# A change to a kernel

A Trainium2 kernel in raw Bass. Each change is traced through the code before it is run; then its result is given, and at the end why.

## The inputs

From the reference program:

~~~python
kernel_name = 'mk_adaln_d1_jaxref_r8_e7a46e'
~~~

The reference program's inputs, by name, type and shape:

~~~text
L0_attn_x: float32 [4, 512, 256]
L0_attn_wq: float32 [2048, 256]
L0_attn_wk: float32 [2048, 256]
L0_attn_wv: float32 [2048, 256]
L0_attn_wo: float32 [256, 2048]
L0_attn_q_norm_w: float32 [128]
L0_attn_k_norm_w: float32 [128]
L0_attn_rope_cos: float32 [256, 64]
L0_attn_rope_sin: float32 [256, 64]
L0_ffn_gate_weight: float32 [64, 256]
L0_ffn_Wg: float32 [64, 176, 256]
L0_ffn_Wu: float32 [64, 176, 256]
L0_ffn_Wd: float32 [64, 256, 176]
L0_ffn_Sg: float32 [352, 256]
L0_ffn_Su: float32 [352, 256]
L0_ffn_Sd: float32 [256, 352]
L0_c: float32 [4, 256]
L0_wmod: float32 [256, 1536]
~~~

## The kernel

This version passes the check below. Parts that the changes do not touch are left out, as marked.

~~~python
from contextlib import ExitStack
import concourse.bass as bass
from concourse import mybir
F32 = mybir.dt.float32
I32 = mybir.dt.int32
U32 = mybir.dt.uint32
F32R = mybir.dt.float32r
ALU = mybir.AluOpType
ACT = mybir.ActivationFunctionType
X = mybir.AxisListType.X
P = 128
B, T, D = 4, 512, 256
TT = T // P
NT = B * TT
NTOK = B * T
KC = D // P
H, DH = 16, 128
CAP = 50.0
E, M = 64, 176
MC = 88
MS = 352
K, NG, GS, TG = 6, 8, 8, 3
C = 96
MSC = [(0, 128), (128, 128), (256, 96)]
OFF = [0, 512, 1024, 896]
PW = 1536
RING = 4
XR = 8
# ... lines 29 to 37 stand in the diff
            return ctx.enter_context(nc.sbuf_tensor(name, shape, dt))
        def sem(name):
# ... lines 40 to 46 stand in the diff
        xs = sb("xs", [P, NT, D])
        rows = sb("rows", [P, B, 4, D])
        modt = sb("modt", [P, 4, B])
        w95 = sb("w95", [P, NT, E])
        ident = sb("ident", [P, P])
        neghalf = sb("neghalf", [P, 8])
        gates = sb("gates", [P, KC, E])
        wgus = sb("wgus", [P, RING, KC, 2 * M])
        wds = sb("wds", [MC, RING, 2, D])
        warena = sb("warena", [P, KC * H * 3 * DH])
        wq = warena[:].rearrange("p (k h c) -> p k h c", k=KC, h=H)
        wos = sb("wos", [P, H, D])
        arena2 = sb("arena2", [P, 8704])
# ... lines 60 to 68 left out
        xn = sb("xn", [P, TT, D])
        qt = sb("qt", [P, T])
# ... lines 71 to 76 stand in the diff
        on = part(TT * DH).rearrange("p (i d) -> p i d", i=TT)
        ot = part(T)
        yacc = part(TT * D).rearrange("p (i d) -> p i d", i=TT)
        wmods = part(KC * 6 * D).rearrange("p (k n) -> p k n", k=KC)
        scb = part(KC * B * P).rearrange("p (k b m) -> p k b m", k=KC, b=B)
        rat = [at[0] - KC * 6 * D - KC * B * P]
        def again(shape, dt=F32):
            n = 1
            for m in shape:
                n *= m
            v = arena2[:, rat[0]:rat[0] + n]
            rat[0] += n
            assert rat[0] <= 8704
            if dt != F32:
                v = v.bitcast(dt)
            if len(shape) == 2:
                return v.rearrange("p (a b) -> p a b", a=shape[0])
            if len(shape) == 3:
                return v.rearrange("p (a b c) -> p a b c", a=shape[0], b=shape[1])
            return v
        h2s = again([KC, T])
        oh = again([TT, K, E])
        sel = again([TT, E])
        cum = again([TT + 1, E])
# ... lines 101 to 108 left out
        w8 = again([TT, 8])
        ei = again([TT, 8], U32)
        eif = again([TT * K])
        slotf = again([TT * K])
        sloti = again([TT * K], I32)
        lastp = again([E])
        rmax = again([E])
# ... lines 116 to 122 stand in the diff
        rden = sb("rden", [P, TT])
        g = sb("g", [P, H])
# ... lines 125 to 133 left out
        shr = warena[:, 0:TT * D].rearrange("p (i d) -> p i d", i=TT)
        acts = warena[:, 4096:4096 + 3 * T].rearrange("p (m t) -> p m t", m=3)
        sg = warena[:, 5632:5632 + 2 * T].rearrange("p (a t) -> p a t", a=2)
# ... lines 137 to 151 stand in the diff
        act = xnf[0:C, 0:2 * M].rearrange("p (u m) -> p u m", u=2)
        actt = xnf[0:MC, 512:512 + 4 * C].rearrange("p (u m c) -> p u m c", u=2, m=2)
        orow = wos[0:C, 0:RING, :]
        accs = [warena[:, (a + 1) * NT * D:(a + 2) * NT * D].rearrange("p (i d) -> p i d", i=NT) for a in range(NACC)]
        tri = sb("tri", [P, P])
        ones = sb("ones", [P, P])
# ... lines 158 to 174 stand in the diff
        xg_in = [sem(f"xg_in{i}") for i in range(XR)]
        w_in = [sem(f"w_in{i}") for i in range(RING)]
        ys = [sem(f"ys{a}") for a in range(NACC)]
        o95s = [sem(f"o95s{i}") for i in range(RING)]
# ... lines 179 to 182 left out
        def cnt(b, n):
            return b * H + (n + 1)
# ... lines 185 to 190 left out
        def is_last(b):
            return isinstance(b, int) and b == B - 1
        def ln1(b):
            return 0 if isinstance(b, int) and b == 0 else 2 * b - 1
        def ln2(b):
# ... lines 196 to 201 stand in the diff
            xr, nf = x.rearrange("(i p) d -> p i d", p=P), 3
            sp.dma_start(xs[:, 0:TT, :], xr[:, 0:TT, :]).then_inc(s["ld_x0"], 16)
# ... lines 204 to 208 left out
            sp.dma_start(xs[:, TT:NT, :], xr[:, TT:NT, :]).then_inc(s["ld_x"], 16)
            sp.dma_start(wos[:], wo).then_inc(s["ld_wo"], 16)
            sp.dma_start(gates[:], gate).then_inc(s["ld_gate"], 16)
            for u in range(RING):
# ... lines 213 to 219 stand in the diff
                             zrow[:].unsqueeze(1).to_broadcast([P, NT, D])).then_inc(s["tables"], 16)
            h2_rows = h2_d.rearrange("(b i p) d -> p b i d", b=B, p=P)
# ... lines 222 to 270 stand in the diff
            for a in range(NACC):
                sp.wait_ge(ys[a], 16 * (E // NACC))
            for b in range(B):
                for a in range(NACC):
                    sp.dma_start(accs[a][:, b * TT:(b + 1) * TT], acc_d[a][b * T:(b + 1) * T].rearrange("(i p) d -> p i d", p=P)).then_inc(acc_in[b], 16)
            for b in range(B):
                sp.wait_ge(s["cmb"], b + 1)
                sp.dma_start(out[b * T:(b + 1) * T].rearrange("(i p) d -> p i d", p=P), xs[:, b * TT:(b + 1) * TT, :]).then_inc(s["outd"], 16)
# ... lines 279 to 281 left out
        def _(pool):
            def hold(c):
                pool.tensor_tensor(holdp[:, c:c + 1], neghalf[:, 0:1], neghalf[:, 0:1], ALU.mult)
            pool.memset(ident[:], 0.0).then_inc(s["consts"], 1)
            pool.memset(tri[:], 1.0).then_inc(s["consts"], 1)
            pool.memset(neghalf[:], -0.5).then_inc(s["consts"], 1)
            pool.wait_ge(s["consts"], 3)
            pool.affine_select(out=ident[:], in_=ident[:], compare_op=ALU.not_equal, fill=1.0, base=0,
                               pattern=[[-1, P]], channel_multiplier=1).then_inc(s["consts"], 1)
            pool.affine_select(out=tri[:], in_=tri[:], compare_op=ALU.is_gt, fill=0.0, base=0,
                               pattern=[[1, P]], channel_multiplier=-1).then_inc(s["consts"], 1)
# ... lines 293 to 300 stand in the diff
            pool.iota(iotat[:], pattern=[[P, NT]], base=0, channel_multiplier=1, allow_small_or_imprecise_dtypes=True).then_inc(s["consts"], 1)
            pool.iota(iotat1[:], pattern=[[P, NT]], base=1, channel_multiplier=1, allow_small_or_imprecise_dtypes=True).then_inc(s["consts"], 1)
            def ln_rstd(l):
                pool.wait_ge(s["aggr"], TT * (l + 1))
                hold(3)
                pool.tensor_scalar(rstd[:], mv[:, :, 1], 1e-5, None, ALU.add).then_inc(s["var_eps"], 1)
# ... lines 307 to 314 left out
            def mask(b, n):
# ... lines 316 to 318 left out
                pool.affine_select(out=d, in_=d, compare_op=ALU.is_ge, fill=0.0, base=0,
                                   pattern=[[0, 3], [1, P]], channel_multiplier=-1).then_inc(s["p_rdy"], 1)
                d = prob[:, OFF[3]:OFF[3] + P]
                pool.affine_select(out=d, in_=d, compare_op=ALU.is_ge, fill=0.0, base=0,
# ... lines 323 to 330 stand in the diff
                mask(b, p)
                if static and p == 1 and has_before(b):
                    ln_rstd(ln2(b - 1))
                if static and p == H - 4 and not is_last(b):
# ... lines 335 to 356 left out
                    period(b + 1, p)
            for p in range(SIDE, H):
# ... lines 359 to 382 stand in the diff
            act_ = nc.scalar.activation
            a.wait_ge(s["ld_c"], 16)
            act_(sc[:], cts[:], ACT.Silu).then_inc(s["silu_c"], 1)
            a.wait_ge(s["silu_c"], 1)
            a.wait_ge(s["modt_ps"], 1)
            act_(modt[:].rearrange("p j b -> p (j b)"), ps[:, 0, 0:4 * B], ACT.Tanh).then_inc(s["modt_sb"], 1)
# ... lines 389 to 403 left out
            def cap(b, n):
                for q, (j, w) in ((1, (0, 512)), (2, (1, 384)), (2, (3, 128)), (3, (2, 256))):
                    a.wait_ge(s["s_rdy"], 3 * cnt(b, n) + (q - 3))
                    act_(prob[:, OFF[j]:OFF[j] + w], sflat[:, OFF[j]:OFF[j] + w], ACT.Tanh,
                         scale=rn[:, bass.ds(head(n), 1), TT + j:TT + j + 1].squeeze(1)).then_inc(s["capped"], 1)
            def exps(b, n):
                a.wait_ge(s["capped"], 4 * cnt(b, n))
                act_(prob[:, 0:1280], prob[:, 0:1280], ACT.Exp, scale=CAP).then_inc(s["expd"], 1)
            def out_t(b, n):
                a.wait_ge(s["ot_ps"], cnt(b, n))
# ... lines 414 to 423 stand in the diff
            def period(b, p):
                static = isinstance(p, int)
# ... lines 426 to 455 left out
                for p in range(SIDE):
                    period(b + 1, p)
# ... lines 458 to 474 stand in the diff
            def e_silu(e, base):
                a.wait_ge(s["gu_ps"], base + e + 1)
                act_(gact[:, e % 2], ps[0:C, 1 + e % 2, 0:M], ACT.Silu).then_inc(s["gact_rdy"], 1)
            def e_orow(e, base):
                a.wait_ge(s["dn_ps"], base + e + 1)
                if isinstance(base, int):
                    if e >= RING:
                        a.wait_ge(ys[e % NACC], 16 * ((e - RING) // NACC + 1))
                        a.wait_ge(o95s[e % RING], 16 * (e // RING))
                else:
# ... lines 485 to 491 stand in the diff
                if not (isinstance(base, int) and base + e + 1 >= E):
# ... lines 493 to 506 stand in the diff
        @block.vector
        def _(v):
            tt, ts, cp = nc.vector.tensor_tensor, nc.vector.tensor_scalar, nc.vector.tensor_copy
# ... lines 510 to 537 left out
            def x_attended(b):
                v.wait_ge(s["y_added"], cnt(b, H - 1))
                tt(yacc, yacc, rows[:, bass.ds(b, 1), 0:1, :].squeeze(1).to_broadcast([P, TT, D]), ALU.mult).then_inc(s["x2_rdy"], 1)
                v.wait_ge(s["x2_rdy"], 2 * b + 1)
                xb = xs[:, bass.ds(b * TT, TT), :]
                tt(xb, xb, yacc, ALU.add).then_inc(s["x2_rdy"], 1)
                v.wait_ge(s["x2_rdy"], 2 * b + 2)
                hold(0)
            def h2_modulated(b):
# ... lines 547 to 553 stand in the diff
            def rows_out(b):
                v.wait_ge(s["rows_ps"], b + 1)
                bk = 4 + 2 * (b % 2)
                cp(rows[:, b], ps[:, bk:bk + 2, :].rearrange("p a (u d) -> p (a u) d", d=D)).then_inc(s["rows_sb"], 1)
# ... lines 558 to 587 left out
            def step(b, ins, wait=True):
                rt[0] += 1
                ins.then_inc(s["rt"], 1)
                if wait:
                    v.wait_ge(s["rt"], STEPS * b + rt[0])
# ... lines 593 to 601 left out
            def route_soft(b):
                rt[0] = 0
                v.wait_ge(s["logit_sb"], b + 1)
                step(b, nc.vector.tensor_reduce(mx, lg, X, ALU.max))
                tt(lg, lg, e3(mx, E), ALU.subtract).then_inc(s["soft"], 1)
            def route_groups(b):
                v.wait_ge(s["rt_exp"], b + 1)
# ... lines 609 to 614 stand in the diff
                i8b = iota8[:].unsqueeze(1).to_broadcast([P, TT, NG])
                step(b, tt(gm, i8b, e3(gif[:, :, 0], NG), ALU.is_equal))
                for k in range(1, TG):
                    step(b, tt(gm2, i8b, e3(gif[:, :, k], NG), ALU.is_equal))
                    step(b, tt(gm, gm, gm2, ALU.add))
                step(b, tt(tmp.rearrange("p i (n c) -> p (i n) c", n=NG), lg.rearrange("p i (n c) -> p (i n) c", n=NG),
                           gm.rearrange("p i n -> p (i n)").unsqueeze(2).to_broadcast([P, TT * NG, GS]), ALU.mult))
            def route_experts(b):
                max8(b, w8, ei, tmp)
                step(b, cp(eif.rearrange("p (i k) -> p i k", i=TT), ei[:, :, 0:K]))
                step(b, tt(oh.rearrange("p i k e -> p (i k) e"), iotae[:].unsqueeze(1).to_broadcast([P, TT * K, E]),
                           eif.unsqueeze(2).to_broadcast([P, TT * K, E]), ALU.is_equal))
            def route_counts(b):
                step(b, nc.vector.tensor_reduce(sel, oh.rearrange("p i k e -> p i e k"), X, ALU.add))
                step(b, cp(cum[:, 0, :], cum[:, TT, :]))
                for i in range(TT):
                    ins = tt(cum[:, i + 1, :], cum[:, i, :], sel[:, i, :], ALU.add)
                    if i < TT - 1:
                        step(b, ins)
                ins.then_inc(s["sel_rdy"], 1)
# ... lines 635 to 641 stand in the diff
                step(b, nc.vector.scalar_tensor_tensor(out=cum[:, 0:TT, :], in0=over, scalar=SKIP, in1=cum[:, 0:TT, :], op0=ALU.mult, op1=ALU.add))
                step(b, tt(oh, oh, cum[:, 0:TT, :].unsqueeze(2).to_broadcast([P, TT, K, E]), ALU.mult))
# ... lines 644 to 652 stand in the diff
                step(b, nc.vector.tensor_reduce(rmax, sel.rearrange("p i e -> p e i"), X, ALU.max))
                tt(lastp, lastp, rmax, ALU.max).then_inc(s["lastp_upd"], 1)
                v.wait_ge(s["lastp_upd"], b + 1)
                assert rt[0] == STEPS, rt[0]
            route = [route_soft, route_groups, route_experts, route_counts, route_slots, route_pairs]
# ... lines 658 to 750 left out
            y_add(B - 1, H - 1)
            x_attended(B - 1)
# ... lines 753 to 791 stand in the diff
                tt(act[:, e % 2], ps[0:C, 1 + e % 2, M:2 * M], gact[:, e % 2], ALU.mult).then_inc(s["act_rdy"], 1)
            def e_act_t(e, base):
                v.wait_ge(s["tr2_ps"], base + e + 1)
                cp(actt[:, e % 2], ps[0:MC, 3, 0:2 * C].rearrange("p (m c) -> p m c", m=2)).then_inc(s["actt_rdy"], 1)
            def e_period(e, base):
                e_mul(e, base)
                if not (isinstance(base, int) and base + e < 1):
                    e_act_t(e - 1, base)
            for e in range(2):
                e_period(e, 0)
            with v.Fori(0, (E - 2) // 2) as r:
# ... lines 803 to 809 stand in the diff
                tt(accs[0][:, sl], accs[0][:, sl], accs[1][:, sl], ALU.add).then_inc(s["cmb2"], 1)
                v.wait_ge(s["cmb2"], 3 * b + 1)
                v.wait_ge(s["cmb_ps"], b + 1)
                tt(accs[0][:, sl], ps[:, 2 * b:2 * b + 2, :].rearrange("p a (u d) -> p (a u) d", d=D), accs[0][:, sl], ALU.add).then_inc(s["cmb2"], 1)
                v.wait_ge(s["cmb2"], 3 * b + 2)
                tt(accs[0][:, sl], accs[0][:, sl], rows[:, b, 3:4, :].to_broadcast([P, TT, D]), ALU.mult).then_inc(s["cmb2"], 1)
# ... lines 816 to 818 left out
        def _(pe):
            mm = pe.matmul
            pe.wait_ge(s["ld_wmod"], 16)
            pe.wait_ge(s["silu_c"], 1)
            for j in range(4):
                for k in range(KC):
                    last = mm(ps[:, 0, j * B:(j + 1) * B], wmods[:, k, j * P:(j + 1) * P], sc[:, k, :], start=(k == 0), stop=(k == KC - 1))
            last.then_inc(s["modt_ps"], 1)
            def mod_rows(b):
                for h in range(2):
                    for k in range(KC):
# ... lines 830 to 839 stand in the diff
                if some(before):
                    pe.wait_ge(s["v_copied"], before)
# ... lines 842 to 844 left out
                pe.wait_ge(s["wl_rdy"], cnt(b, n))
                for i in range(TT):
# ... lines 847 to 850 left out
                    for k in range(KC):
                        for m, (hp, wp) in enumerate(((hth, wh), (hth, wl), (htl, wh))):
                            last = mm(ps[:, i, 0:3 * DH], hp[:, k, i * P:(i + 1) * P], wp[:, k, :],
# ... lines 854 to 880 left out
            def proj(b, n):
                pe.wait_ge(s["ot_rdy"], cnt(b, n))
                for i in range(TT):
                    last = mm(yps[:, i, :], ot[:, i * P:(i + 1) * P], wos[:, bass.ds(head(n), 1), :].squeeze(1), start=True, stop=True)
                last.then_inc(s["y_rdy"], 1)
            def pv(b, n):
# ... lines 887 to 889 left out
                for i in range(TT):
                    o = ps[:, 7, i * (DH + 1):(i + 1) * (DH + 1)] if i < 3 else ps[:, 6, 256:257 + DH]
                    for j in range(i + 1):
                        c = OFF[j] + (i - j) * P
                        last = mm(o, prob[:, c:c + P], vx[:, bass.ds((vslot(n) * TT + j) * (DH + 1), DH + 1)],
                                  start=(j == 0), stop=(j == i))
                last.then_inc(s["o_rdy"], 1)
# ... lines 897 to 916 stand in the diff
                if some(cnt(b, p - 1)):
                    o_t(b, p - 1)
                if not (is_last(b) and static and p == H - 1):
# ... lines 920 to 968 left out
            for p in range(SIDE, H):
                period(B - 1, p)
# ... lines 971 to 1012 stand in the diff
                for k in range(KC):
                    last = pe.transpose(ps[:, 0, k * C:(k + 1) * C], xg[0:C, e % XR, k * P:(k + 1) * P], ident[0:C, 0:C])
                last.then_inc(s["tr1_ps"], 1)
            def gu(e, base, use):
                pe.wait_ge(s["xgt_rdy"], base + e + 1)
                pe.wait_ge(w_in[e % RING], 32 * use)
                for k in range(KC):
                    last = mm(ps[0:C, 1 + e % 2, 0:2 * M], xgt[:, e % 2, k, :], wgus[:, e % RING, k, :], start=(k == 0), stop=(k == KC - 1))
# ... lines 1021 to 1027 left out
            def down(e, base):
                pe.wait_ge(s["actt_rdy"], base + e + 1)
                if not (isinstance(base, int) and base + e < 2):
                    pe.wait_ge(s["orow_rdy"], base + e - 1)
                for m in range(2):
                    last = mm(ps[0:C, 4 + e % 2, 0:D], actt[:, e % 2, m, :], wds[:, e % RING, m, :], start=(m == 0), stop=(m == 1))
                last.then_inc(s["dn_ps"], 1)
            def period(e, base, r):
                static = isinstance(base, int)
                if not (static and base + e + 1 >= E):
                    tr1(e + 1, base, r + 1 if e + 1 < XR else r + 2)
                gu(e, base, (XR // RING) * r + (e // RING + 1))
                if not (static and base + e < 1):
# ... lines 1041 to 1047 stand in the diff
            with pe.Fori(1, E // XR - 1) as r:
                for e in range(XR):
                    period(e, r * XR, r)
# ... lines 1051 to 1097 left out
~~~

## The check

Each version is built for the chip and then run in the instruction-level simulator with its race detector on. The run must end, and the outputs must be finite and agree with the reference within bounds. A version can fail by a data race, a semaphore race, a deadlock, NaN or inf, wrong values, a read of memory that it has not written, or a refusal by the build. The simulator fills memory that was never written with NaN and refuses most reads of bytes that still belong to an earlier tile.

## Change 1, to the kernel above

~~~diff
--- before.py
+++ after.py
@@ -29,9 +29,11 @@
 AHEAD = 7
 SIDE = 12
 STEPS = 45
+RW = 322
+TOK = D + E
 NACC = 2
 SKIP = 8192.0
-NOTOK = 4096.0
+NOTOK = 4096
 def build(nc, x, wqkv, wo, qkw, cossin, ct, wmod, gate, sgu, sd, wgu, wd, out):
     with ExitStack() as ctx:
         def sb(name, shape, dt=F32):
@@ -40,7 +42,7 @@
             return ctx.enter_context(nc.semaphore(name))
         ps = ctx.enter_context(nc.psum_tensor("ps", [P, 8, 512], F32))
         h2_d = nc.dram_tensor("h2_rows", (NTOK, D), F32, kind="Internal").ap()
-        tab_d = nc.dram_tensor("slot_table", (E * C, 2), F32, kind="Internal").ap()
+        buf_d = nc.dram_tensor("slot_rows", (E * C, RW), F32, kind="Internal").ap()
         h2t_d = nc.dram_tensor("h2_transposed", (B, P, KC * T), F32, kind="Internal").ap()
         acc_d = [nc.dram_tensor(f"acc{a}", (NTOK, D), F32, kind="Internal").ap() for a in range(NACC)]
         o95_d = nc.dram_tensor("last_rows", (E, D), F32, kind="Internal").ap()
@@ -71,6 +73,9 @@
         kt = sb("kt", [P, T])
         prob = sb("prob", [P, PW])
         vx = sb("vx", [P, 4 * TT * (DH + 1)])
+        pay = sb("pay", [P, TT, RW])
+        lrow = sb("lrow", [E, RW])
+        lidx = sb("lidx", [E, 1], I32)
         sq = part(TT * 2 * DH).rearrange("p (i c d) -> p i c d", i=TT, c=2)
         qn = part(TT * DH).rearrange("p (i d) -> p i d", i=TT)
         kr = part(TT * DH).rearrange("p (i d) -> p i d", i=TT)
@@ -116,7 +121,6 @@
         lg = again([TT, E])
         mx = again([TT])
         rs = again([TT])
-        pair = again([TT, K, 2])
         ss = sb("ss", [P, 2 * TT])
         rtmp = sb("rtmp", [P, 2 * TT])
         rn = sb("rn", [P, H, 2 * TT])
@@ -137,15 +141,10 @@
         sgus = warena[:, 6656:6656 + KC * 2 * MS].rearrange("p (k u m) -> p k u m", k=KC, u=2)
         h2t = warena[:, 8064:8064 + B * KC * T].rearrange("p (b k t) -> p b k t", b=B, k=KC)
         sds = wos[:, 8:11, :]
-        w95t = arena2[0:E, XR * D:XR * D + NTOK]
-        lastr = vx[0:E, 192:194]
-        tabs = vx[0:E, 200:392].rearrange("p (s c) -> p s c", c=2)
-        gidx = vx[0:C, 392:456].bitcast(I32)
-        sidx = vx[0:C, 456:520].bitcast(I32)
-        idf = vx[0:C, 520:584]
-        wcol = vx[0:C, 584:648]
+        w95t = warena[0:E, 1024:1024 + NTOK]
+        lastf = vx[0:E, 192:193]
         o95 = vx[0:E, 648:904]
-        xg = arena2[:, 0:XR * D].rearrange("p (u d) -> p u d", u=XR)
+        xg = arena2[:, 0:XR * RW].rearrange("p (u d) -> p u d", u=XR)
         xgt = qt[:, 0:2 * KC * C].rearrange("p (u k c) -> p u k c", u=2, k=KC)
         gact = kt[0:C, 0:2 * M].rearrange("p (u m) -> p u m", u=2)
         xnf = xn[:].rearrange("p i d -> p (i d)")
@@ -158,17 +157,16 @@
         iota8 = sb("iota8", [P, NG])
         iotae = sb("iotae", [P, E])
         iota96 = sb("iota96", [P, E])
-        iotat = sb("iotat", [P, NT])
+        iotat = sb("iotat", [P, NT], I32)
         iotat1 = sb("iotat1", [P, NT])
-        fill = sb("fill", [E, C, 2])
         zrow = sb("zrow", [P, D])
         names = """ld_x0 ld_wq0 ld_x ld_c ld_wmod ld_small ld_wqkv ld_wo ld_gate ld_sh consts fills zeros tables
             silu_c scb_rdy modt_ps rows_ps modt_sb rows_sb clamp cb_rdy g_rdy
             wh_rdy wl_rdy h_full h_high stats aggr var_eps rstd_rdy xn_rdy hmod xt_ps ht_rdy h2t_out h2_out logit_ps logit_sb
             qkv_rdy squared k_copied v_copied ss_rdy r_tmp r_rdy q_scaled qt_ps kt_ps qt_rdy kt_rdy
             s_rdy capped expd p_rdy o_rdy den_rdy o_normed ot_ps ot_rdy y_rdy y_added h2s_rdy x2_rdy
-            ones_rdy rt soft rt_exp sel_rdy pos_rdy lastp_rdy lastt_ps slot_rdy tabw tab_free last_in lastp_upd carry pos_used tabl tabr tabt tabt_sb
-            last_out w95_ps w95_sb idx_rdy sg_ps sg_act sa_rdy sdn_ps shr_rdy
+            ones_rdy lrow_rdy rt soft rt_exp sel_rdy pos_rdy lastp_rdy lastt_ps slot_rdy tabw tab_free last_in lastp_upd carry pos_used last_gat
+            last_out w95_ps w95_sb ld_sh3 sg_ps sg_act sa_rdy sdn_ps shr_rdy
             tr1_ps xgt_rdy gu_ps gact_rdy act_rdy tr2_ps actt_rdy dn_ps orow_rdy
             x_shared o95_ld cmb_ps cmb cmb2 outd""".split()
         s = {n: sem(n) for n in names}
@@ -196,6 +194,8 @@
             return 2 * B - 1 if is_last(b) else 2 * b + 2
         def vslot(n):
             return n % 4
+        def sbank(b):
+            return 6 if is_last(b) else 0
         @block.sync
         def _(sp):
             sp.dma_start(cts[:], ct).then_inc(s["ld_c"], 16)
@@ -213,7 +213,8 @@
                 sp.dma_start(wgus[:, u], wgu[u]).then_inc(w_in[u], 16)
                 sp.dma_start(wds[:, u], wd[u]).then_inc(w_in[u], 16)
             sp.wait_ge(s["fills"], 2)
-            sp.dma_start(tab_d.rearrange("(e s) c -> e (s c)", e=E), fill[:].rearrange("e s c -> e (s c)")).then_inc(s["tables"], 16)
+            sp.dma_start(buf_d.rearrange("(a p) c -> p a c", p=P),
+                         pay[:, 0, :].unsqueeze(1).to_broadcast([P, E * C // P, RW])).then_inc(s["tables"], 16)
             sp.wait_ge(s["zeros"], 1)
             for a in range(NACC):
                 sp.dma_start(acc_d[a].rearrange("(i p) d -> p i d", p=P),
@@ -222,49 +223,63 @@
             sp.sem_inc(s["tab_free"], 1)
             with sp.Fori(0, B - 1) as b:
                 sp.wait_ge(s["hmod"], 2 * b + 2)
-                sp.dma_start(h2_rows[:, bass.ds(b, 1)].squeeze(1), xn[:]).then_inc(s["h2_out"], 16)
+                sp.dma_start(h2_rows[:, bass.ds(b, 1)].squeeze(1), pay[:, :, 0:D]).then_inc(s["h2_out"], 16)
                 sp.wait_ge(s["h2s_rdy"], b + 1)
                 sp.dma_start(h2t_d[bass.ds(b, 1)].squeeze(0), h2s.rearrange("p k t -> p (k t)")).then_inc(s["h2t_out"], 16)
                 sp.wait_ge(s["tabw"], 16 * TT * K * (b + 1))
                 sp.sem_inc(s["tab_free"], 1)
+            sp.wait_ge(s["wl_rdy"], B * H)
+            sp.wait_ge(s["y_rdy"], cnt(B - 1, 11))
+            sp.wait_ge(s["h2t_out"], 16 * (B - 1))
+            sp.dma_start(sgus, sgu).then_inc(s["ld_sh"], 16)
+            sp.dma_start(h2t[:, 0:B - 1].rearrange("p b k t -> p b (k t)"), h2t_d[0:B - 1].rearrange("b p n -> p b n")).then_inc(s["ld_sh"], 16)
+            sp.dma_start(sds[:, 0:2, :], sd[0:2 * P, :].rearrange("(m p) d -> p m d", p=P)).then_inc(s["ld_sh"], 16)
+            sp.dma_start(sds[0:MS - 2 * P, 2, :], sd[2 * P:MS, :]).then_inc(s["ld_sh"], 16)
             sp.wait_ge(s["hmod"], 2 * B)
-            sp.dma_start(h2_rows[:, B - 1], xn[:]).then_inc(s["h2_out"], 16)
+            sp.dma_start(h2_rows[:, B - 1], pay[:, :, 0:D]).then_inc(s["h2_out"], 16)
             sp.wait_ge(s["h2s_rdy"], B)
             sp.dma_start(h2t_d[B - 1], h2s.rearrange("p k t -> p (k t)")).then_inc(s["h2t_out"], 16)
-            sp.wait_ge(s["logit_ps"], B)
             sp.wait_ge(s["h2t_out"], 16 * B)
-            sp.dma_start(h2t.rearrange("p b k t -> p b (k t)"), h2t_d.rearrange("b p n -> p b n")).then_inc(s["ld_sh"], 16)
-            sp.dma_start(sgus, sgu).then_inc(s["ld_sh"], 16)
-            sp.dma_start(sds[:, 0:2, :], sd[0:2 * P, :].rearrange("(m p) d -> p m d", p=P)).then_inc(s["ld_sh"], 16)
-            sp.dma_start(sds[0:MS - 2 * P, 2, :], sd[2 * P:MS, :]).then_inc(s["ld_sh"], 16)
-            sp.wait_ge(s["lastp_rdy"], 2)
+            sp.dma_start(h2t[:, B - 1].rearrange("p k t -> p (k t)"), h2t_d[B - 1]).then_inc(s["ld_sh3"], 16)
+            sp.wait_ge(s["last_gat"], 16)
             sp.wait_ge(s["tables"], 16 * (1 + NACC))
             sp.wait_ge(s["tabw"], 16 * NT * K)
-            sp.dma_start(tab_d.rearrange("(e s) c -> e s c", e=E)[:, C - 1, :], lastr).then_inc(s["last_out"], 16)
+            sp.dma_start(buf_d.rearrange("(e s) c -> e s c", e=E)[:, C - 1, :], lrow[:]).then_inc(s["last_out"], 16)
             sp.wait_ge(s["last_out"], 16)
-            sp.dma_start(tabs.rearrange("e s c -> e (s c)"), tab_d.rearrange("(e s) c -> e (s c)", e=E)).then_inc(s["tabl"], 16)
+            for e in range(XR):
+                sp.dma_start(xg[0:C, e, :], buf_d[e * C:(e + 1) * C, :]).then_inc(xg_in[e], 16)
             def gate_up(base, u):
                 sp.wait_ge(s["gu_ps"], base + (u + 1))
-                sp.dma_start(wgus[:, u], wgu[bass.ds(base + (RING + u), 1)].squeeze(0)).then_inc(w_in[u], 16)
+                sp.dma_start(wgus[:, u % RING], wgu[bass.ds(base + (RING + u), 1)].squeeze(0)).then_inc(w_in[u % RING], 16)
+            def rows_in(base, u):
+                sp.wait_ge(ys[u % NACC], (base + (u - RING + NACC - u % NACC)) * (16 // NACC))
+                sp.dma_start(xg[0:C, (u + RING) % XR, :], buf_d[bass.ds((base + (u + RING)) * C, C), :]).then_inc(xg_in[(u + RING) % XR], 16)
             def last_row(base, u):
                 sp.wait_ge(s["orow_rdy"], base + (u + 1))
                 sp.dma_start(o95_d[bass.ds(base + u, 1)], orow[C - 1:C, u % RING, :]).then_inc(o95s[u % RING], 16)
-            def down_and_row(base, u):
+            def down(base, u):
                 sp.wait_ge(s["dn_ps"], base + (u + 1))
                 sp.dma_start(wds[:, u % RING], wd[bass.ds(base + (RING + u), 1)].squeeze(0)).then_inc(w_in[u % RING], 16)
-                last_row(base, u)
-            for u in range(RING):
-                gate_up(0, u)
-                if u >= 2:
-                    down_and_row(0, u - 2)
-            with sp.Fori(1, E // RING - 1) as r:
-                for u in range(RING):
-                    gate_up(r * RING, u)
-                    down_and_row(r * RING, u - 2)
-            for u in (-2, -1):
-                down_and_row(E - RING, u)
-            for u in range(RING):
-                last_row(E - RING, u)
+            def sp_period(base, u):
+                first = isinstance(base, int) and base == 0
+                last = isinstance(base, int) and base == E - XR
+                if not (last and u >= XR - RING):
+                    gate_up(base, u)
+                if not (first and u < 2):
+                    if not (last and u - 2 >= XR - RING):
+                        down(base, u - 2)
+                    last_row(base, u - 2)
+                if not (first and u < RING) and not (last and u >= XR - RING):
+                    rows_in(base, u)
+            for u in range(XR):
+                sp_period(0, u)
+            with sp.Fori(1, E // XR - 1) as r:
+                for u in range(XR):
+                    sp_period(r * XR, u)
+            for u in range(XR):
+                sp_period(E - XR, u)
+            last_row(E - XR, XR - 2)
+            last_row(E - XR, XR - 1)
             for u in range(RING):
                 sp.wait_ge(o95s[u], 16 * (E // RING))
             sp.dma_start(o95, o95_d).then_inc(s["o95_ld"], 16)
@@ -293,8 +308,10 @@
             pool.memset(ones[:], 1.0).then_inc(s["consts"], 1)
             pool.memset(vx[:], 1.0).then_inc(s["ones_rdy"], 1)
             pool.memset(zrow[:], 0.0).then_inc(s["zeros"], 1)
-            pool.memset(fill[:, :, 0:1], NOTOK).then_inc(s["fills"], 1)
-            pool.memset(fill[:, :, 1:2], 0.0).then_inc(s["fills"], 1)
+            pool.memset(pay[:, 0, 0:TOK], 0.0).then_inc(s["fills"], 1)
+            pool.memset(pay[:, 0, TOK:RW].bitcast(I32), NOTOK).then_inc(s["fills"], 1)
+            pool.memset(lrow[:, D:TOK], 1.0).then_inc(s["lrow_rdy"], 1)
+            pool.memset(lrow[:, TOK:RW].bitcast(I32), NOTOK).then_inc(s["lrow_rdy"], 1)
             pool.iota(iota8[:], pattern=[[1, NG]], base=0, channel_multiplier=0, allow_small_or_imprecise_dtypes=True).then_inc(s["consts"], 1)
             pool.iota(iotae[:], pattern=[[1, E]], base=0, channel_multiplier=0, allow_small_or_imprecise_dtypes=True).then_inc(s["consts"], 1)
             pool.iota(iota96[:], pattern=[[C, E]], base=0, channel_multiplier=0, allow_small_or_imprecise_dtypes=True).then_inc(s["consts"], 1)
@@ -323,8 +340,8 @@
                                    pattern=[[1, P]], channel_multiplier=-1).then_inc(s["p_rdy"], 1)
             def table(ks):
                 for i, k in ks:
-                    pool.indirect_dma_start(tab_d, bass.IndirectOffsetOnAxis(ap=sloti[:, i * K + k:i * K + k + 1], axis=0),
-                                            pair[:, i, k, :], None, bounds_check=E * C - 1, oob_is_err=False).then_inc(s["tabw"], 16)
+                    pool.indirect_dma_start(buf_d, bass.IndirectOffsetOnAxis(ap=sloti[:, i * K + k:i * K + k + 1], axis=0),
+                                            pay[:, i, :], None, bounds_check=E * C - 1, oob_is_err=False).then_inc(s["tabw"], 16)
             ik = [(i, k) for i in range(TT) for k in range(K)]
             def period(b, p):
                 static = isinstance(p, int)
@@ -359,24 +376,20 @@
                 period(B - 1, p)
             ln_rstd(ln2(B - 1))
             pool.wait_ge(s["slot_rdy"], B)
-            table(ik)
-            def gather(e):
-                if e >= XR:
-                    pool.wait_ge(s["tr1_ps"], e - XR + 1)
-                pool.indirect_dma_start(xg[0:C, e % XR, :], None, h2_d, bass.IndirectOffsetOnAxis(ap=gidx[:, e:e + 1], axis=0),
-                                        bounds_check=NTOK - 1, oob_is_err=False).then_inc(xg_in[e % XR], 16)
-            pool.wait_ge(s["idx_rdy"], 4)
+            table(ik[0:12])
+            pool.wait_ge(s["lastp_rdy"], 1)
             pool.wait_ge(s["h2_out"], 16 * B)
-            for e in range(AHEAD):
-                gather(e)
+            pool.wait_ge(s["lrow_rdy"], 2)
+            pool.indirect_dma_start(lrow[:, 0:D], None, h2_d, bass.IndirectOffsetOnAxis(ap=lidx[:, 0:1], axis=0),
+                                    bounds_check=NTOK - 1, oob_is_err=False).then_inc(s["last_gat"], 16)
+            table(ik[12:])
             for e in range(E):
-                if e + AHEAD < E:
-                    gather(e + AHEAD)
+                pool.wait_ge(xg_in[e % XR], 16 * (e // XR + 1))
                 pool.wait_ge(s["orow_rdy"], e + 1)
                 if e >= NACC:
                     pool.wait_ge(ys[e % NACC], 16 * (e // NACC))
-                pool.indirect_dma_start(acc_d[e % NACC], bass.IndirectOffsetOnAxis(ap=sidx[0:C - 1, e:e + 1], axis=0),
-                                        orow[0:C - 1, e % RING, :], None, bounds_check=NTOK - 1, oob_is_err=False,
+                pool.indirect_dma_start(acc_d[e % NACC], bass.IndirectOffsetOnAxis(ap=xg[0:C, e % XR, TOK:TOK + 1].bitcast(I32), axis=0),
+                                        orow[0:C, e % RING, :], None, bounds_check=NTOK - 1, oob_is_err=False,
                                         compute_op=ALU.add).then_inc(ys[e % NACC], 16)
         @block.scalar
         def _(a):
@@ -414,10 +427,10 @@
                 act_(ot, ps[:, 7, :], ACT.Copy).then_inc(s["ot_rdy"], 1)
             def h2_static(b):
                 a.wait_ge(s["xt_ps"], ln2(b) + 1)
-                act_(h2s, ps[:, 0:KC, :], ACT.Copy).then_inc(s["h2s_rdy"], 1)
+                act_(h2s, ps[:, sbank(b):sbank(b) + KC, :], ACT.Copy).then_inc(s["h2s_rdy"], 1)
             def logits_out(b):
                 a.wait_ge(s["logit_ps"], b + 1)
-                act_(lg, ps[:, 0, 0:TT * E].rearrange("p (i e) -> p i e", i=TT), ACT.Copy).then_inc(s["logit_sb"], 1)
+                act_(lg, ps[:, sbank(b), 0:TT * E].rearrange("p (i e) -> p i e", i=TT), ACT.Copy).then_inc(s["logit_sb"], 1)
             def route_exp(b):
                 a.wait_ge(s["soft"], b + 1)
                 act_(lg, lg, ACT.Exp).then_inc(s["rt_exp"], 1)
@@ -458,17 +471,21 @@
             for p in range(SIDE, H):
                 period(B - 1, p)
             out_t(B - 1, H - 1)
+            def shared_silu(b, m):
+                m0, mw = MSC[m]
+                a.wait_ge(s["sg_ps"], b * 3 + (m + 1))
+                if b * 3 + m >= 2:
+                    a.wait_ge(s["sa_rdy"], b * 3 + m - 1)
+                act_(sg[0:mw, m % 2, :], ps[0:mw, 2 * (m % 2), :], ACT.Silu).then_inc(s["sg_act"], 1)
+            shared_silu(0, 0)
+            shared_silu(0, 1)
             h2_static(B - 1)
             logits_out(B - 1)
             route_exp(B - 1)
-            with a.Fori(0, B) as b:
-                for m, (m0, mw) in enumerate(MSC):
-                    a.wait_ge(s["sg_ps"], b * 3 + (m + 1))
-                    if m < 2:
-                        a.wait_ge(s["sa_rdy"], b * 3 + max(m - 1, 0) if m else b * 3)
-                    else:
-                        a.wait_ge(s["sa_rdy"], b * 3 + 1)
-                    act_(sg[0:mw, m % 2, :], ps[0:mw, 2 * (m % 2), :], ACT.Silu).then_inc(s["sg_act"], 1)
+            shared_silu(0, 2)
+            for b in range(1, B):
+                for m in range(3):
+                    shared_silu(b, m)
             def e_xgt(e, base):
                 a.wait_ge(s["tr1_ps"], base + e + 1)
                 act_(xgt[:, e % 2], ps[:, 0, 0:KC * C].rearrange("p (k c) -> p k c", k=KC), ACT.Copy).then_inc(s["xgt_rdy"], 1)
@@ -485,7 +502,7 @@
                     a.wait_ge(ys[e % NACC], (base + e - RING + NACC - e % NACC) * (16 // NACC))
                     a.wait_ge(o95s[e % RING], (base + e - e % RING) * (16 // RING))
                 act_(orow[:, e % RING, :], ps[0:C, 4 + e % 2, 0:D], ACT.Copy,
-                     scale=wcol[:, bass.ds(base + e, 1)]).then_inc(s["orow_rdy"], 1)
+                     scale=xg[0:C, e % XR, bass.ds(D + (base + e), 1)]).then_inc(s["orow_rdy"], 1)
             def e_period(e, base):
                 if e == 0 and isinstance(base, int):
                     e_xgt(0, 0)
@@ -493,14 +510,13 @@
                     e_xgt(e + 1, base)
                 e_silu(e, base)
                 if not (isinstance(base, int) and base + e < 2):
-                    e_orow(e - 2, base) if e >= 2 or isinstance(base, int) else e_orow(e - 2 + RING, base - RING)
-            a.wait_ge(s["idx_rdy"], 4)
-            for e in range(RING):
+                    e_orow(e - 2, base) if e >= 2 or isinstance(base, int) else e_orow(e - 2 + XR, base - XR)
+            for e in range(XR):
                 e_period(e, 0)
-            with a.Fori(1, E // RING - 1) as r:
-                for e in range(RING):
-                    e_period(e, r * RING)
-            for e in range(E - RING, E):
+            with a.Fori(1, E // XR - 1) as r:
+                for e in range(XR):
+                    e_period(e, r * XR)
+            for e in range(E - XR, E):
                 e_period(e, 0)
             e_orow(E - 2, 0)
             e_orow(E - 1, 0)
@@ -547,7 +563,9 @@
                 v.wait_ge(s["xn_rdy"], TT * (ln2(b) + 1))
                 tt(xn[:], xn[:], rows[:, bass.ds(b, 1), 2:3, :].squeeze(1).to_broadcast([P, TT, D]), ALU.mult).then_inc(s["hmod"], 1)
                 v.wait_ge(s["hmod"], 2 * b + 1)
-                tt(xn[:], xn[:], rows[:, bass.ds(b, 1), 1:2, :].squeeze(1).to_broadcast([P, TT, D]), ALU.add).then_inc(s["hmod"], 1)
+                v.wait_ge(s["tables"], 16 * (1 + NACC))
+                v.wait_ge(s["tab_free"], b + 1)
+                tt(pay[:, :, 0:D], xn[:], rows[:, bass.ds(b, 1), 1:2, :].squeeze(1).to_broadcast([P, TT, D]), ALU.add).then_inc(s["hmod"], 1)
             v.wait_ge(s["silu_c"], 1)
             for k in range(KC):
                 cp(scb[:, k], sc[:, k].unsqueeze(2).to_broadcast([P, B, P])).then_inc(s["scb_rdy"], 1)
@@ -609,6 +627,8 @@
                 step(b, nc.vector.tensor_reduce(rs, lg, X, ALU.add))
                 step(b, nc.vector.reciprocal(rs, rs))
                 step(b, tt(lg, lg, e3(rs, E), ALU.mult))
+                step(b, cp(pay[:, :, D:TOK], lg), False)
+                step(b, cp(pay[:, :, TOK].bitcast(I32), iotat[:, bass.ds(b * TT, TT)]), False)
                 step(b, nc.vector.tensor_reduce(gsc.rearrange("p i n -> p (i n)"), lg.rearrange("p i (n c) -> p (i n) c", n=NG), X, ALU.max))
                 max8(b, g8, gi, gsc)
                 step(b, cp(gif, gi))
@@ -635,7 +655,7 @@
             def route_slots(b):
                 v.wait_ge(s["sel_rdy"], b + 1)
                 v.wait_ge(s["pos_rdy"], b + 1)
-                posv = ps[:, 0, 0:TT * E].rearrange("p (i e) -> p i e", e=E)
+                posv = ps[:, sbank(b), 0:TT * E].rearrange("p (i e) -> p i e", e=E)
                 step(b, ts(over, posv, float(C - 1), None, ALU.is_ge))
                 tt(cum[:, 0:TT, :], posv, iota96[:].unsqueeze(1).to_broadcast([P, TT, E]), ALU.add).then_inc(s["pos_used"], 1)
                 v.wait_ge(s["pos_used"], b + 1)
@@ -644,9 +664,7 @@
                 v.wait_ge(s["tab_free"], b + 1)
                 step(b, nc.vector.tensor_reduce(slotf, oh.rearrange("p i k e -> p (i k) e"), X, ALU.add))
             def route_pairs(b):
-                step(b, cp(sloti, slotf))
-                step(b, cp(pair[:, :, :, 0], iotat[:, bass.ds(b * TT, TT)].unsqueeze(2).to_broadcast([P, TT, K])))
-                cp(pair[:, :, :, 1], w8[:, :, 0:K]).then_inc(s["slot_rdy"], 1)
+                cp(sloti, slotf).then_inc(s["slot_rdy"], 1)
                 step(b, tt(over, over, sel, ALU.mult))
                 step(b, tt(w95[:, bass.ds(b * TT, TT), :], over, tmp, ALU.mult))
                 step(b, tt(sel, sel, e3(iotat1[:, bass.ds(b * TT, TT)], E), ALU.mult))
@@ -753,39 +771,49 @@
             ln_stats(ln2(B - 1), B - 1)
             ln_norm(ln2(B - 1), B - 1)
             h2_modulated(B - 1)
-            for part_ in route:
-                part_(B - 1)
+            def shared_mul(b, m):
+                m0, mw = MSC[m]
+                v.wait_ge(s["sg_act"], b * 3 + (m + 1))
+                if m == 0 and b > 0:
+                    v.wait_ge(s["sdn_ps"], 2 * b)
+                tt(acts[0:mw, m, :], ps[0:mw, 2 * (m % 2) + 1, :], sg[0:mw, m % 2, :], ALU.mult).then_inc(s["sa_rdy"], 1)
+            def shared_add(b):
+                for q in range(2):
+                    v.wait_ge(s["sdn_ps"], 2 * b + (q + 1))
+                    if b > 0:
+                        v.wait_ge(s["x_shared"], b)
+                    tt(shr[:, 2 * q:2 * q + 2, :], ps[:, 4 + q, :].rearrange("p (i d) -> p i d", i=2),
+                       rows[:, b, 3:4, :].to_broadcast([P, 2, D]), ALU.mult).then_inc(s["shr_rdy"], 1)
+                v.wait_ge(s["shr_rdy"], 2 * b + 2)
+                xb = xs[:, b * TT:(b + 1) * TT, :]
+                tt(xb, xb, shr, ALU.add).then_inc(s["x_shared"], 1)
+            shared_mul(0, 0)
+            shared_mul(0, 1)
+            route_soft(B - 1)
+            route_groups(B - 1)
+            shared_mul(0, 2)
+            route_experts(B - 1)
+            shared_add(0)
+            route_counts(B - 1)
+            shared_mul(1, 0)
+            shared_mul(1, 1)
+            route_slots(B - 1)
+            route_pairs(B - 1)
             v.wait_ge(s["lastt_ps"], 1)
-            nc.vector.tensor_reduce(lastr[:, 0:1], ps[0:E, 6, 0:P], X, ALU.max).then_inc(s["last_in"], 1)
+            nc.vector.tensor_reduce(lastf, ps[0:E, 7, 0:P], X, ALU.max).then_inc(s["last_in"], 1)
             v.wait_ge(s["last_in"], 1)
-            ts(lastr[:, 0:1], lastr[:, 0:1], -1.0, 0.0, ALU.add, ALU.max).then_inc(s["lastp_rdy"], 1)
-            nc.vector.memset(lastr[:, 1:2], 1.0).then_inc(s["lastp_rdy"], 1)
+            ts(lastf, lastf, -1.0, 0.0, ALU.add, ALU.max).then_inc(s["last_in"], 1)
+            v.wait_ge(s["last_in"], 2)
+            cp(lidx[:], lastf).then_inc(s["lastp_rdy"], 1)
+            shared_mul(1, 2)
+            shared_add(1)
             for q in range(4):
                 v.wait_ge(s["w95_ps"], q + 1)
                 cp(w95t[:, q * T:(q + 1) * T], ps[0:E, 6 + q % 2, :]).then_inc(s["w95_sb"], 1)
-            with v.Fori(0, B) as b:
-                for m, (m0, mw) in enumerate(MSC):
-                    v.wait_ge(s["sg_act"], b * 3 + (m + 1))
-                    if m == 0:
-                        v.wait_ge(s["sdn_ps"], 2 * b)
-                    tt(acts[0:mw, m, :], ps[0:mw, 2 * (m % 2) + 1, :], sg[0:mw, m % 2, :], ALU.mult).then_inc(s["sa_rdy"], 1)
-                for q in range(2):
-                    v.wait_ge(s["sdn_ps"], 2 * b + (q + 1))
-                    cp(shr[:, 2 * q:2 * q + 2, :], ps[:, 4 + q, :].rearrange("p (i d) -> p i d", i=2)).then_inc(s["shr_rdy"], 1)
-                v.wait_ge(s["shr_rdy"], 2 * b + 2)
-                tt(shr, shr, rows[:, bass.ds(b, 1), 3:4, :].squeeze(1).to_broadcast([P, TT, D]), ALU.mult).then_inc(s["x_shared"], 1)
-                v.wait_ge(s["x_shared"], 2 * b + 1)
-                xb = xs[:, bass.ds(b * TT, TT), :]
-                tt(xb, xb, shr, ALU.add).then_inc(s["x_shared"], 1)
-            v.wait_ge(s["tabt"], 1)
-            cp(idf, ps[0:C, 6, 0:E]).then_inc(s["tabt_sb"], 1)
-            cp(wcol, ps[0:C, 6, E:2 * E]).then_inc(s["idx_rdy"], 1)
-            v.wait_ge(s["tabt_sb"], 1)
-            cp(sidx, idf).then_inc(s["idx_rdy"], 1)
-            v.wait_ge(s["idx_rdy"], 2)
-            ts(idf, idf, float(NTOK - 1), None, ALU.min).then_inc(s["idx_rdy"], 1)
-            v.wait_ge(s["idx_rdy"], 3)
-            cp(gidx, idf).then_inc(s["idx_rdy"], 1)
+            for b in range(2, B):
+                for m in range(3):
+                    shared_mul(b, m)
+                shared_add(b)
             def e_mul(e, base):
                 v.wait_ge(s["gact_rdy"], base + e + 1)
                 v.wait_ge(s["gu_ps"], base + e + 1)
@@ -803,7 +831,7 @@
                 e_period(2, r * 2)
                 e_period(3, r * 2)
             e_act_t(E - 1, 0)
-            v.wait_ge(s["x_shared"], 2 * B)
+            v.wait_ge(s["x_shared"], B)
             for b in range(B):
                 sl = slice(b * TT, (b + 1) * TT)
                 v.wait_ge(acc_in[b], 16 * NACC)
@@ -830,10 +858,10 @@
                         last = mm(ps[:, 4 + 2 * (b % 2) + h, :], scb[:, k, b, :], wmods[:, k, 2 * D + h * T:2 * D + (h + 1) * T],
                                   start=(k == 0), stop=(k == KC - 1))
                 last.then_inc(s["rows_ps"], 1)
-            def xn_t():
+            def xn_t(src, bank):
                 for k in range(KC):
                     for i in range(TT):
-                        last = pe.transpose(ps[:, k, i * P:(i + 1) * P], xn[:, i, k * P:(k + 1) * P], ident[:])
+                        last = pe.transpose(ps[:, bank + k, i * P:(i + 1) * P], src[:, i, k * P:(k + 1) * P], ident[:])
                 last.then_inc(s["xt_ps"], 1)
             def qkv(b, n):
                 before = cnt(b, n - 1)
@@ -897,20 +925,20 @@
             pe.wait_ge(s["consts"], 4)
             def h1_t(b):
                 pe.wait_ge(s["xn_rdy"], TT * (ln1(b) + 1))
-                xn_t()
+                xn_t(xn, 0)
             def h2_t(b):
                 pe.wait_ge(s["hmod"], 2 * b + 2)
-                xn_t()
+                xn_t(pay, sbank(b))
             def router(b):
                 pe.wait_ge(s["h2s_rdy"], b + 1)
                 for i in range(TT):
                     for k in range(KC):
-                        last = mm(ps[:, 0, i * E:(i + 1) * E], h2s[:, k, i * P:(i + 1) * P], gates[:, k, :], start=(k == 0), stop=(k == KC - 1))
+                        last = mm(ps[:, sbank(b), i * E:(i + 1) * E], h2s[:, k, i * P:(i + 1) * P], gates[:, k, :], start=(k == 0), stop=(k == KC - 1))
                 last.then_inc(s["logit_ps"], 1)
             def positions(b):
                 pe.wait_ge(s["sel_rdy"], b + 1)
-                mm(ps[:, 0, 0:TT * E], tri[:], sel.rearrange("p i e -> p (i e)"), start=True, stop=False)
-                mm(ps[:, 0, 0:TT * E], ones[:], cum[:, 0:TT, :].rearrange("p i e -> p (i e)"), start=False, stop=True).then_inc(s["pos_rdy"], 1)
+                mm(ps[:, sbank(b), 0:TT * E], tri[:], sel.rearrange("p i e -> p (i e)"), start=True, stop=False)
+                mm(ps[:, sbank(b), 0:TT * E], ones[:], cum[:, 0:TT, :].rearrange("p i e -> p (i e)"), start=False, stop=True).then_inc(s["pos_rdy"], 1)
             def period(b, p):
                 static = isinstance(p, int)
                 scores(b, p)
@@ -971,42 +999,55 @@
             o_t(B - 1, H - 1)
             pe.wait_ge(s["y_added"], cnt(B - 1, H - 2))
             proj(B - 1, H - 1)
-            h2_t(B - 1)
-            router(B - 1)
-            pe.wait_ge(s["logit_sb"], B)
-            positions(B - 1)
-            pe.wait_ge(s["lastp_upd"], B)
-            pe.transpose(ps[0:E, 6, 0:P], lastp, ident[:]).then_inc(s["lastt_ps"], 1)
-            pe.wait_ge(s["lastp_rdy"], 2)
-            for q in range(4):
-                if q >= 2:
-                    pe.wait_ge(s["w95_sb"], q - 1)
-                for i in range(TT):
-                    last = pe.transpose(ps[0:E, 6 + q % 2, i * P:(i + 1) * P], w95[:, q * TT + i, :], ident[:])
-                last.then_inc(s["w95_ps"], 1)
-            pe.wait_ge(s["ld_sh"], 64)
-            with pe.Fori(0, B) as b:
-                for m, (m0, mw) in enumerate(MSC):
-                    pe.wait_ge(s["sa_rdy"], b * 3 + (m - 1) if m else b * 3)
-                    for u in range(2):
-                        for k in range(KC):
-                            last = mm(ps[0:mw, 2 * (m % 2) + u, :], sgus[:, k, u, m0:m0 + mw], h2t[:, bass.ds(b, 1), k, :].squeeze(1),
-                                      start=(k == 0), stop=(k == KC - 1))
-                    last.then_inc(s["sg_ps"], 1)
+            def shared_up(b, m):
+                m0, mw = MSC[m]
+                if b * 3 + m >= 2:
+                    pe.wait_ge(s["sa_rdy"], b * 3 + m - 1)
+                for u in range(2):
+                    for k in range(KC):
+                        last = mm(ps[0:mw, 2 * (m % 2) + u, :], sgus[:, k, u, m0:m0 + mw], h2t[:, b, k, :], start=(k == 0), stop=(k == KC - 1))
+                last.then_inc(s["sg_ps"], 1)
+            def shared_down(b):
                 pe.wait_ge(s["sa_rdy"], b * 3 + 3)
+                if b > 0:
+                    pe.wait_ge(s["shr_rdy"], 2 * b)
                 for q in range(2):
-                    pe.wait_ge(s["shr_rdy"], 2 * b)
                     for i in range(2 * q, 2 * q + 2):
                         for m, (m0, mw) in enumerate(MSC):
                             last = mm(ps[:, 4 + q, (i % 2) * D:(i % 2 + 1) * D], acts[0:mw, m, i * P:(i + 1) * P], sds[0:mw, m, :],
                                       start=(m == 0), stop=(m == 2))
                     last.then_inc(s["sdn_ps"], 1)
-            pe.wait_ge(s["tabl"], 16)
+            pe.wait_ge(s["ld_sh"], 64)
+            shared_up(0, 0)
+            shared_up(0, 1)
+            h2_t(B - 1)
+            router(B - 1)
+            shared_up(0, 2)
+            pe.wait_ge(s["y_added"], cnt(B - 1, H - 1))
+            shared_down(0)
+            shared_up(1, 0)
+            shared_up(1, 1)
+            pe.wait_ge(s["logit_sb"], B)
+            positions(B - 1)
+            shared_up(1, 2)
+            pe.wait_ge(s["lastp_upd"], B)
+            pe.transpose(ps[0:E, 7, 0:P], lastp, ident[:]).then_inc(s["lastt_ps"], 1)
+            shared_down(1)
+            pe.wait_ge(s["lastp_rdy"], 1)
+            for q in range(4):
+                if q >= 2:
+                    pe.wait_ge(s["w95_sb"], q - 1)
+                for i in range(TT):
+                    last = pe.transpose(ps[0:E, 6 + q % 2, i * P:(i + 1) * P], w95[:, q * TT + i, :], ident[:])
+                last.then_inc(s["w95_ps"], 1)
+            for b in range(2, B):
+                if b == B - 1:
+                    pe.wait_ge(s["ld_sh3"], 16)
+                for m in range(3):
+                    shared_up(b, m)
+                shared_down(b)
             pe.wait_ge(s["w95_sb"], 4)
             pe.wait_ge(s["shr_rdy"], 2 * B)
-            for c in range(2):
-                last = pe.transpose(ps[0:C, 6, c * E:(c + 1) * E], tabs[:, :, c], ident[0:E, 0:E])
-            last.then_inc(s["tabt"], 1)
             def tr1(e, base, use):
                 pe.wait_ge(xg_in[e % XR], 16 * use)
                 pe.wait_ge(s["xgt_rdy"], base + e)
@@ -1041,7 +1082,6 @@
                     tr2(e + XR - 1, base - XR) if e < 1 else tr2(e - 1, base)
                 if not (static and base + e < 2):
                     down(e + XR - 2, base - XR) if e < 2 else down(e - 2, base)
-            pe.wait_ge(s["idx_rdy"], 4)
             tr1(0, 0, 1)
             for e in range(XR):
                 period(e, 0, 0)
~~~

### Trace

1. Inventory, in diff order.
- Constants: RW=322, TOK=320, NOTOK an int. `slot_table` becomes `slot_rows` (6144 x 322).
- New `pay` [P,4,322], `lrow` [64,322], `lidx`. `pair`, `fill`, `tabs`, `gidx`, `sidx`, `wcol` go.
- `w95t` moves to warena 1024..3072. `xg` widens to 8*322=2576 words. `iotat` becomes I32.
- `sbank(b)`: bank 6 for the last batch, else 0.
- SP: fill from `pay`; shared weights loaded earlier; `xg` loaded by plain DMA; trips of 8.
- Pool: row scatter, `last_gat`, scatter index taken from `xg`.
- Scalar: unrolled shared silu, scale from `xg`, trips of 8.
- Vector: h2 goes into `pay`; two copies in `route_groups`; shared work interleaved with routing.
- PE: transposes of `pay`, shared work interleaved, `tabt` removed.

2. Space. `pay` 5152 B, `lrow` 1288 B and `lidx` 4 B replace `fill` (768 B), about 5.7 KB more per partition. Lines 60 to 68 and 125 to 133 are left out, so no total can be formed.

3. Step count. `route_pairs` loses two `step` calls and `route_groups` gains two, so `assert rt[0] == STEPS` still sees 45. The new ones skip the wait, but the next waited step requires the running total, which includes both.

4. Can `h2_modulated(b)` overwrite `pay` too early? The fill DMA is covered by `v.wait_ge(s["tables"], 48)`. Scatters of batch b-1 are covered by `tab_free >= b+1`: one initial increment, then one after `tabw >= 16*24*b`. For b=3 the requirement is 4, and SP gives 1+3. The `h2_out` DMA also reads `pay`, and no printed vector line waits on it. Its former source was `xn`, rewritten by the LN code whose body is left out; no hunk removes a wait there, and `xn_rdy` precedes the new write. The deciding line is hidden.

5. Payload before scatter. `hmod` leads through PE, scalar and vector to `slot_rdy`. The weight copy and token copy precede `cp(sloti, slotf)` with waited steps between. `lg` holds the normalised probabilities, and `w8` took its values from the masked `lg`, so column D+e carries the same weight. Token copies are int32 below 2^24, within the Vector engine's exact range.

6. Which words of `pay` are ever written? Columns 0..255 by `h2_modulated`, 256..319 and 320 in `route_groups`, and column 321 only for i=0 by `pool.memset(pay[:, 0, TOK:RW]...`. For i=1..3 column 321 is never written, yet `pay[:, i, :]` sends all 322 words. If the DMA is let through, that NaN pad reaches `buf_d` and `xg` column 321. Does anything use it? `tr1` reads 0..255, the scale reads 256..319, the index reads `TOK:TOK+1`. No arithmetic touches it and no output carries it. It is still a DMA read of unwritten words: a risk that stands.

7. Last row. `lrow` holds gathered h2, weights 1.0 and token 4096. Pool waits `lastp_rdy`, `h2_out` 64 and `lrow_rdy` 2. SP waits `last_gat`, 48 on `tables` and `tabw` 1536, then writes row 95. Scattering 96 rows is harmless: index 4096 exceeds `NTOK - 1` and is skipped; duplicates exist only among skipped entries.

8. `xg` reuse. `rows_in(0,4)` loads expert 8 into slot 0 and waits ys[0] >= (0+2)*8=16, the scatter of expert 0. At base 8, u=0, expert 12 into slot 4 waits 48: experts 0, 2 and 4. At base 56, u=3 loads expert 63. The scatter follows `orow_rdy`, hence the scale read and `tr1`, so all three readers are done. Pool serialises each `ys` stream, so no partial count from a later scatter helps a wait.

9. SP queue. `gate_up` stops at u=3 of the last trip (expert 63). `down` covers u-2 up to 3. `last_row` finishes with 62 and 63. Rows arrive four ahead while `tr1` needs one ahead. Scalar at base 8, e=0 calls `e_orow(6, 0)` in effect: ys[0] >= (6-4+2)*8=32 is expert 2, and o95s[2] >= (6-2)*4=16 is expert 2. Progress holds.

10. Shared weights into live storage? `wl_rdy` at B*H ends the reads of `wq`. `sds` covers wos heads 8..10; `y_rdy >= cnt(B-1,11)` means projections 0..11 are done, provided `head` (left out) maps n to n. Four DMAs give `ld_sh` 64; batch 3 uses `ld_sh3`.

11. Banks 0..3. Chunks 3b+2 and 3b+3 both use banks 0/1, and `sa_rdy >= 3b+2` alone would be too small. `shared_down(b)` lies between them on PE and waits `3b+3`, which closes it; scalar inherits that through `sg_ps`. Banks 4/5: `y_added` for head 15 protects `shared_down(0)`, `shr_rdy` the later ones.

12. Banks 6/7. `h2_t` follows `proj`, which waits `ot_rdy`, so the bank 7 read has ended. Router waits `h2s_rdy`, positions waits `logit_sb`. `lastp` goes to bank 7, and the `w95` transposes wait `lastp_rdy`, raised after vector has read both banks.

13. Tail cycle? PE: up00, up01, h2_t, router, up02, down0, up10, up11, positions, up12, lastp, down1. Vector: mul00, mul01, soft, groups, mul02, experts, add0, counts, mul10, mul11, slots, pairs, lastp, mul12, add1. Scalar: silu00, silu01, h2s, logits, exp, silu02, then the rest. Each wait points to an earlier entry of another list. `x_shared` counts one per batch and the final wait is B. `lastp_rdy` does not depend on Pool's second half of scatters. No cycle.

14. Arena overlap. The printed parts place `sq`, `qn`, `kr`, `on`, `ot` under words 0..2576, assuming no hidden part precedes them. `last_out` follows the whole attention tail, so they are dead. `w95t` lies between `shr` (0..1024) and `accs` (4096 up).

15. Weighing. Waits, banks and counts agree throughout. The riskiest new access is the pad word, column 321 for i=1..3. If the simulator objects to a DMA copying unwritten words, the first failure is that read. No compute instruction consumes the word, since the index slice `TOK:TOK+1` stops before it, so the forecast leans to a pass with that reservation.

Verdict before the run: it passes the check (chance of passing: 60 in 100).

### Result

The version read memory that it had not written, or went out of bounds.

~~~text
RuntimeError: Attempt to read data for sbuf tensor pay (id: 27) accessed memory that's partially uninitialized
~~~

## Trying a fix

Step 6 found this: the uninitialised part of `pay` is column 321 for i=1..3, read when `table` sends `pay[:, i, :]`. The repair must write that pad before any scatter; widening the `NOTOK` memset over all i does so under the existing `fills` count.

~~~diff
--- before.py
+++ after.py
@@ -310,5 +310,5 @@
             pool.memset(zrow[:], 0.0).then_inc(s["zeros"], 1)
             pool.memset(pay[:, 0, 0:TOK], 0.0).then_inc(s["fills"], 1)
-            pool.memset(pay[:, 0, TOK:RW].bitcast(I32), NOTOK).then_inc(s["fills"], 1)
+            pool.memset(pay[:, :, TOK:RW].bitcast(I32), NOTOK).then_inc(s["fills"], 1)
             pool.memset(lrow[:, D:TOK], 1.0).then_inc(s["lrow_rdy"], 1)
             pool.memset(lrow[:, TOK:RW].bitcast(I32), NOTOK).then_inc(s["lrow_rdy"], 1)
~~~

Every column of `pay` is now written before a scatter. The wider memset precedes the vector writes through `fills`, the fill DMA and the full `tables` count of 48, so it adds no race, and no count or space changes. `lrow` is already covered. The remaining risk is a later fault that the early stop hid, in the overlapped tail, the reuse of `pay` after `h2_out`, or the row ring. Chance of passing: 72 in 100.

The patched version passed the check.

The run confirms the cause and the patch; no chip was used. For the check the patch cures the fault: the pad of all four rows now holds `NOTOK`, and the hunk was the only one tried, so it is what turned the result. It adds no wait and gives up no part of the change. Setting `RW = 321`, which leaves no pad column, is another place to mend, not run.

## Why change 1 failed

The deciding rule is the check's own: a DMA source counts as a read, so every word it names has to be written first, whether or not anything uses the copy. Before the change `fill` and `pair` had two columns each, and both were written in full. On a chip the stale word would reach column 321 of `xg`, which `tr1`, the scale and the index slice leave unread.

On a chip. Only the checker objects to this; by the code and the pages no harm to the result on a chip follows (not run).

The trace in hindsight. Step 6 found the exact place and even called it a DMA read of unwritten words. Step 15 then discounted it with "If the simulator objects to a DMA copying unwritten words" and leaned to a pass because no compute instruction uses the word.

The assumption left unchecked was that an unwritten word matters only when arithmetic consumes it. The printed check lists "a read of memory that it has not written" as a failure in its own right, separate from NaN in an output, and makes no exception for a DMA source. The scatters run for all four i, so the read is certain on every schedule.

The uneven memset also stood beside its own counterexample: `lrow[:, TOK:RW]` is filled over its whole extent.

The patched version leaves every wait, bank and threshold as steps 3 to 13 counted them, and it passes.

To carry over. When a change pads a DMA payload, list the writers of every column for every row index sent; under this check an unwritten pad word in a DMA source fails even if nothing downstream uses it.
